# A change to a kernel

A Trainium2 kernel in raw Bass. Each change is traced through the code before it is run; then its result is given, and at the end why.

## The inputs

From the reference program:

~~~python
kernel_name = 'mk_seq_preln_d1_jaxref_r8_f6f91c'
~~~

The reference program's inputs, by name, type and shape:

~~~text
L0_attn_x: float32 [16, 256, 128]
L0_attn_Wd_q_w: float32 [128, 64]
L0_attn_Wd_q_b: float32 [64]
L0_attn_Wu_q_w: float32 [64, 128]
L0_attn_Wu_q_b: float32 [128]
L0_attn_Wq_r_w: float32 [64, 128]
L0_attn_Wq_r_b: float32 [128]
L0_attn_Wk_r_w: float32 [128, 128]
L0_attn_Wk_r_b: float32 [128]
L0_attn_Wd_kv_w: float32 [128, 64]
L0_attn_Wd_kv_b: float32 [64]
L0_attn_Wu_k_w: float32 [64, 128]
L0_attn_Wu_k_b: float32 [128]
L0_attn_Wu_v_w: float32 [64, 128]
L0_attn_Wu_v_b: float32 [128]
L0_attn_Wo_w: float32 [128, 128]
L0_attn_Wo_b: float32 [128]
L0_ffn_gate_w: float32 [128, 24]
L0_ffn_gate_b: float32 [24]
L0_ffn_w1: float32 [24, 128, 512]
L0_ffn_b1: float32 [24, 512]
L0_ffn_w2: float32 [24, 512, 128]
L0_ffn_b2: float32 [24, 128]
~~~

## The kernel

This version passes the check below. Parts that the changes do not touch are left out, as marked.

~~~python
from contextlib import ExitStack
import numpy as np
import concourse.bass as bass
from concourse import mybir
F32 = mybir.dt.float32
BF16 = mybir.dt.bfloat16
U32 = mybir.dt.uint32
I32 = mybir.dt.int32
ALU = mybir.AluOpType
ACT = mybir.ActivationFunctionType
AX = mybir.AxisListType
P = 128
NB, S, D = 16, 256, 128
H, HD = 16, 8
DQ = 64
NE, DF, TOPK = 24, 512, 2
FC = DF // P
QT = S // P
T = NB * S
NT = T // P
NG = 4
NQ = H // NG
NP = 3
VW = 32
KR = NP * NP * HD
SCALE = float(H + 2 * DQ) ** -0.5
EPS = 1e-5
REG = T + P
ROWW = D + 4
TILES = (TOPK * T + NE * (P - 1)) // P
UNROLL, SLOTS = 8, 8
TILES = -(-TILES // UNROLL) * UNROLL
CHUNKS = (2, 4, 4, 4, 4, 4, 4, 2, 2, 1, 1)
FIRST = tuple(sum(CHUNKS[:c]) for c in range(len(CHUNKS)))
NC = len(CHUNKS)
ON_PE = 8
assert sum(CHUNKS) == NT and max(CHUNKS[:ON_PE]) * D <= 512
EARLY = 24
FIRST_LOADS, AHEAD = 2, 4
assert (NB - 4) * S * TOPK - NE * (P - 1) >= EARLY * P and EARLY % UNROLL == 0
FIRST_PLAN, TAKEN, PLAN = 13, 16, 36
OUTSIDE = 2.0 * TOPK * T
BLANK = 16
C_ID = 0
C_COS = C_ID + P
C_SIN = C_COS + S
C_TRI = C_SIN + S
C_ONE = C_TRI + P
C_EXP = C_ONE + P
C_BASE = C_EXP + NE
C_PART = C_BASE + NE
C_LATE = C_PART + 1
NCONST = C_LATE + 1
W_D = 0
W_B = W_D + P
W_KR = W_B + 8
W_U = W_KR + 2 * P
W_O = W_U + 5 * P
W_G = W_O + P
W_B1 = W_G + NE
NW = W_B1 + NE * FC
R_O, R_G = 0, P
NR = R_G + NE
def by_dimension():
    return np.arange(D).reshape(H, HD).T.reshape(-1)
def by_tile():
    return np.arange(D).reshape(2, 2, NG, HD).transpose(0, 2, 1, 3).reshape(-1)
# ... lines 68 to 87 left out
def result_rows():
    p, t, k = np.ogrid[0:P, 0:NT, 0:TOPK]
    return (TOPK * (NT * p + t) + k).astype(np.uint32).reshape(P, NT * TOPK)
def build(nc, x_in, w_in, r_in, b2_in, w1_in, w2_in, c_in, rows_in, out):
    with ExitStack() as ctx:
        def sb(name, shape, dt=F32):
            return ctx.enter_context(nc.sbuf_tensor(name, shape, dt))
        def ps(name, shape):
            return ctx.enter_context(nc.psum_tensor(name, shape, F32))
        def sem(name):
            return ctx.enter_context(nc.semaphore(name))
        dispatched = nc.dram_tensor("dispatched", (P + NE * REG, ROWW), F32, kind="Internal").ap()
        weighed_out = nc.dram_tensor("weighed_out", (2, P, S), F32, kind="Internal").ap()
        inverse_out = nc.dram_tensor("inverse_out", (H, S), F32, kind="Internal").ap()
        parts_out = nc.dram_tensor("parts_out", (2, NP, D * S), BF16, kind="Internal").ap()
        results = nc.dram_tensor("results", (TOPK * T, D), F32, kind="Internal").ap()
# ... lines 104 to 107 left out
        w1 = sb("w1", [P, NE, DF + D])
        w2 = sb("w2", [P, NE, FC, D])
# ... lines 110 to 137 left out
        outT = sb("outT", [P, S])
        spread = w2[:, :, :, :].rearrange("p e c d -> p (e c d)")[:, 0:2 * H * S].bitcast(BF16).rearrange(
            "p (i z h s) -> p i z h s", i=2, z=2, h=H)
        qrows = [spread[:, i, 0, :, :] for i in range(2)]
# ... lines 142 to 177 left out
        tT = [work[:, 10 * S - (i + 1) * P:10 * S - i * P] for i in range(2)]
        w1s = [sb(f"w1s{i}", [P, DF + D])[:, :] for i in range(2)]
        w1s += [vm[i][:, :, :, :].rearrange("p t h f -> p (t h f)")[:, 0:DF + D] for i in range(2)]
        hT = [pr[i][:, :, 0, 0:P] for i in range(2)]
        yo = [pr[i // NG][:, i % NG, 1, 0:D] for i in range(SLOTS)]
# ... lines 183 to 196 left out
        def own_columns(i, first, n):
            v = vm[i][:, :, :, :]
            return bass.AP(tensor=v.tensor, offset=v.offset + first,
                           ap=[v.ap[0], [2 * VW, QT * H // 2], [VW + VW // 2, 2], [1, n]])
        ident = consts[:, C_ID:C_ID + P]
        mturn = pa[0:NP * NG * QT, 0:P]
        IN_USE = 2 * H * S // DF
        SPREAD = 16 * (NP + 1)
        HALF = H // 2
        ld_x0, ld_x1, ld_x2, ld_id, ld_t, ld_c, ld_wd, ld_w, ld_wo, ld_x, ld_r, ld_w1, ld_b2, ld_w2 = (sem(n) for n in (
            "ld_x0", "ld_x1", "ld_x2", "ld_id", "ld_t", "ld_c", "ld_wd", "ld_w", "ld_wo", "ld_x", "ld_r", "ld_w1", "ld_b2", "ld_w2"))
        lead_st = sem("lead_st")
        set_v, set_p, bias_st = sem("set_v"), sem("set_p"), sem("bias_st")
# ... lines 210 to 243 left out
        def wait(eng, s, value):
            if isinstance(value, int) and value <= 0:
                return
            eng.wait_ge(s, value)
        def known_count(eng, value):
            return value if isinstance(value, int) else eng.compute_val(value)
        def wait_apart(eng, s, value):
            if isinstance(value, int):
                wait(eng, s, value)
                return
            value = known_count(eng, value)
            eng.wait_ge(ld_c, 16)
            eng.wait_ge(s, value)
        def pipeline(eng, step):
            for b in range(4):
                step(b, b % 2)
            with eng.Fori(0, (NB - 8) // 2) as i:
                for odd in range(2):
                    step(i * 2 + (4 + odd), odd)
            for b in range(NB - 4, NB):
                step(b, b % 2)
# ... lines 265 to 275 left out
        def sent_before(m, s):
            return (m - s) * (QT * TOPK * 8)
        def chunk(c):
            first, n = FIRST[c] * TOPK * D, CHUNKS[c] * TOPK * D
            return w1[:, :, :].rearrange("p e f -> p (e f)")[:, first:first + n].rearrange("p (t k d) -> p t k d", t=CHUNKS[c], k=TOPK)
        def chunk_rows(c):
            return slice(FIRST[c], FIRST[c] + CHUNKS[c])
        def in_bank(c, i, n):
            return sum_banks[c][:, i * D:(i + n) * D]
        class Tile:
            def __init__(self, turn, k, ahead):
                self.n = turn * UNROLL + (k + ahead)
                self.round, self.slot = turn * (UNROLL // SLOTS) + (k + ahead) // SLOTS, (k + ahead) % SLOTS
                self.pair = self.slot % 2
                self.real = not isinstance(self.n, int) or 0 <= self.n < TILES
        def expert_of(eng, tile):
            return eng.value_load(table[0:1, 0, bass.ds(tile.n, 1)], min_val=0, max_val=NE - 1)
        class Held:
            def __init__(self, b):
                known = isinstance(b, int)
                self.attend, self.lead, self.project, self.prepare = (not known or b + i < NB for i in range(4))
                self.weigh, self.mix, self.route, self.send = (not known or 0 <= b - i < NB for i in (1, 2, 3, 4))
        def leading(b, s, q):
            return (b, s, q + 3) if q < 1 else (b + 1, 1 - s, q - 1)
        def turning(b, s, q):
            return (b, s, q + 2) if q < 2 else (b + 1, 1 - s, q - 2)
        def leads(held, q):
            return held.attend if q < 1 else held.lead
        def turns(held, q):
            return held.attend if q < 2 else held.lead
        def score_bank(h):
            return 1 if h == H - 1 else h % 3
        def last_of_bank(h):
            for back in range(1, H):
                if score_bank((h - back) % H) == score_bank(h):
                    return h - back
        block = ctx.enter_context(nc.Block())
        @block.sync
        def _(sp):
# ... lines 315 to 323 left out
            sp.dma_start(consts[:, C_TRI:NCONST], c_in[:, C_TRI:NCONST]).then_inc(ld_c, 16)
            sp.dma_start(brow[:, :], r_in.partition_broadcast(P)).then_inc(ld_r, 16)
            sp.dma_start(x_all[:, 4 * QT:NT, :], xv[:, 4 * QT:NT, :]).then_inc(ld_x, 16)
            sp.dma_start(rows[:, :, :], rows_in.rearrange("p (t k) -> p t k", t=NT)).then_inc(ld_x, 16)
            w1v = w1_in.rearrange("p (e f) -> p e f", e=NE)
            w2v = w2_in.rearrange("p (e c d) -> p e c d", e=NE, c=FC)
            def store_parts(m):
                done, read = known_count(sp, m + 1), known_count(sp, m * SPREAD)
                wait(sp, part3_done, done)
                for half in range(2):
                    wait(sp, spread_in[half], read)
                sp.dma_start(parts_out.rearrange("z i (p s) -> p (z i) s", s=S),
                             qkp[:, :, :, :].rearrange("p z i s -> p (z i) s")).then_inc(stored_parts, 16)
            def heads_of(half):
                return slice(half * HALF, (half + 1) * HALF), slice(half * HALF * S, (half + 1) * HALF * S)
            def spread_keys(m, s, half):
                stores, scored = known_count(sp, (m + 1) * 16), known_count(sp, (m - 2) * H + (half + 1) * HALF)
# ... lines 341 to 346 left out
            def spread_queries(s, half, parts):
                w = NP * HD
                hs, fs = heads_of(half)
                for i in parts:
                    sp.dma_start(qrows[s][w * i:w * (i + 1), hs, :],
                                 parts_out[0].rearrange("i (d f) -> d i f", d=HD)[:, :, fs]).then_inc(spread_in[half], 16)
            def spread_rows(m, s, half):
                spread_keys(m, s, half)
                spread_queries(s, half, range(NP))
            def add_maxima(m, s, j):
                turned = known_count(sp, m * NQ + (j + 1))
                wait(sp, mt_done, turned)
                sp.dma_start(qrows[s][KR:KR + NP, NG * j:NG * j + NG, :], mrow[j % 2][:, :]).then_inc(max_in[j], 16)
            def store_weighed(b):
                done, read = known_count(sp, b + 1), known_count(sp, b * 16)
                wait(sp, pv_done, done)
                wait(sp, nums_in, read)
                wait(sp, few_in, read)
                sp.dma_start(weighed_out.rearrange("r p s -> p r s"), weighed_sb[:, :, :]).then_inc(weighed_st, 16)
            def weighed_rows():
                return weighed_out.rearrange("r (c i x) s -> (r c i) (x s)", c=NG, i=2)
            def load_few(b):
                stores, stored_inv = known_count(sp, (b + 1) * 16), known_count(sp, b * 16)
                wait(sp, weighed_st, stores)
                wait(sp, inv_out, stored_inv)
                sp.dma_start(few[:, :], weighed_rows()[:, 0:S].rearrange("n (k w) -> n k w", k=HD)).then_inc(few_in, 16)
            def store_inverse(b):
                done, read = known_count(sp, b + 1), known_count(sp, b * 16)
                wait(sp, inv_st, done)
                wait(sp, sums_in, read)
                sp.dma_start(inverse_out.rearrange("n (k w) -> n k w", k=HD), few[:, :]).then_inc(inv_out, 16)
            def load_weighed(b):
                stores, used = known_count(sp, (b + 1) * 16), known_count(sp, b)
                wait(sp, weighed_st, stores)
                wait(sp, wo_full, used)
                sp.dma_start(outT[:, :], weighed_rows()[:, S:(HD + 1) * S]).then_inc(nums_in, 16)
                wait(sp, inv_out, stores)
                wait(sp, norm_st, used)
                sp.dma_start(sums[:, :], inverse_out[:, None, :].broadcast_to([H, HD, S])).then_inc(sums_in, 16)
            def last_step(b, s):
                store_weighed(b - 1)
                add_maxima(b, s, 2)
                load_few(b - 1)
                add_maxima(b, s, 3)
                store_inverse(b - 1)
                first_tiles()
                load_weighed(b - 1)
                for k in range(FIRST_LOADS, AHEAD):
                    load_tile(Tile(0, k, 0))
                store_weighed(b)
            def step(b, s):
                held = Held(b)
                known = isinstance(b, int)
                if known and b == NB - 1:
                    last_step(b, s)
                    return
                far = held.lead and not (known and b == 0)
                if far:
                    spread_keys(b + 1, 1 - s, 1)
                    spread_queries(1 - s, 1, range(1))
                if held.weigh:
                    store_weighed(b - 1)
                if held.attend:
                    add_maxima(*turning(b, s, 0))
                if far:
                    spread_queries(1 - s, 1, range(1, NP))
                if held.project and not (known and b < 2):
                    e = (b - 2) * (NE // (NB - 4))
                    sp.dma_start(w1[:, bass.ds(e, NE // (NB - 4)), 0:DF], w1v[:, bass.ds(e, NE // (NB - 4)), :]).then_inc(ld_w1, 16)
                if known and b < 2:
                    e = slice(b * NE // 2, (b + 1) * NE // 2)
                    sp.dma_start(w1[:, e, DF:DF + D], b2_in.partition_broadcast(P).rearrange("p (e d) -> p e d", e=NE)[:, e, :]
                                 ).then_inc(ld_b2, 16)
                if held.weigh:
                    load_few(b - 1)
                if held.attend:
                    add_maxima(*turning(b, s, 1))
                if held.weigh:
                    store_inverse(b - 1)
                if held.project:
                    store_parts(b + 2)
                if held.lead:
                    add_maxima(*turning(b, s, 2))
                if held.weigh:
                    load_weighed(b - 1)
                if held.project:
                    spread_rows(b + 2, s, 0)
                if held.lead:
                    add_maxima(*turning(b, s, 3))
                if known and b < 3:
                    unused_weights(b + 1)
                if not known or b < NE // 2:
                    if known and b == 0:
                        sp.wait_ge(blank_st, 1)
                    ahead = dispatched[bass.ds(b * (2 * REG), 2 * REG), :].rearrange("(e r) w -> e (r w)", e=2)[:, 0:P * ROWW]
                    sp.dma_start(ahead.rearrange("e (p f) -> p e f", p=BLANK),
                                 blank[:, None, :].broadcast_to([BLANK, 2, P // BLANK * ROWW])).then_inc(blank_out, 16)
            def unused_weights(n):
                es = slice(IN_USE + 2 * n, IN_USE + 2 * n + 2)
                sp.dma_start(w2[:, es, :, :], w2v[:, es, :, :]).then_inc(ld_w2, 16)
            def load_tile(t):
                first = sp.value_load(table[0:1, 1, bass.ds(t.n, 1)], min_val=0, max_val=NE * REG)
                wait(sp, ridx_done, t.n - (SLOTS - 1))
                sp.dma_start(tin[t.slot][:, :], dispatched[bass.ds(first, P), :]).then_inc(tile_in[t.slot], 16)
            def first_tiles():
                sp.wait_ge(table_done, 1)
                for i in range(2):
                    sp.wait_ge(sent[i], QT * TOPK * 16 * (NB - 4) // 2)
                for k in range(FIRST_LOADS):
                    load_tile(Tile(0, k, 0))
            def load_last(b):
                sp.wait_ge(weighed_st, (b + 1) * 16)
                sp.wait_ge(norm_st, b)
                sp.dma_start(sums[:, :], weighed_rows()[:, None, 0:S].broadcast_to([H, HD, S])).then_inc(sums_in, 16)
                sp.wait_ge(wo_full, b)
                sp.dma_start(outT[:, :], weighed_rows()[:, S:(HD + 1) * S]).then_inc(nums_in, 16)
            store_parts(0)
            sp.wait_ge(neg_st, 2)
            for half in range(2):
                spread_rows(0, 0, half)
            unused_weights(0)
            store_parts(1)
            add_maxima(0, 0, 0)
            sp.wait_ge(neg_st, 4)
            spread_rows(1, 1, 0)
            add_maxima(0, 0, 1)
            spread_rows(1, 1, 1)
            pipeline(sp, step)
            def finish_attention(n):
                if n == 6:
                    load_last(NB - 1)
            def late_tiles():
                sp.wait_ge(table_done, 2)
                for i in range(2):
                    sp.wait_ge(sent[i], QT * TOPK * 16 * NB // 2)
                sp.wait_ge(blank_out, 16 * (NE // 2))
            def step(turn, k):
                t = Tile(turn, k, 0)
                if not t.real:
                    return
                if isinstance(t.n, int):
                    finish_attention(t.n)
                if not isinstance(t.n, int) or t.n >= AHEAD:
                    load_tile(t)
            tile_pipeline(sp, step, late_tiles)
# ... lines 492 to 503 left out
        def _(pe):
# ... lines 505 to 512 left out
            def turn_max(b, s, q):
                m, s, j = turning(b, s, q)
                if q == 0:
                    wait(pe, sc_done, min(b - 2, NB - 2) if isinstance(b, int) else b - 2)
                elif q == 1:
                    wait(pe, x2_done, b - 1)
                elif q == 2:
                    wait(pe, rank_done, b - 1)
                else:
                    wait(pe, x2T_done, b - 1)
                wait(pe, split_done, m * NQ + (j + 1))
# ... lines 524 to 545 left out
            def out_bias():
                pe.wait_ge(vst_done, 2)
                nc.tensor.matmul(pb[:, 0:D], sums[:, 0:D], wts[:, W_O:W_O + P], start=True, stop=True).then_inc(obias_full, 1)
            def x_turned(b, bank):
                wait(pe, xn_done, b + 1)
                if not isinstance(b, int) or b > 1:
                    wait(pe, vst_done, b)
                for t in range(QT):
                    mm = nc.tensor.transpose(bank[:, t * P:(t + 1) * P], xn[:, t, :], ident)
                mm.then_inc(xT_full, 1)
            def compress(b, bank):
                wait(pe, xT_done, b + 1)
                nc.tensor.matmul(bank[:, 0:S], wts[:, W_D:W_D + P], xnT[:, :], start=True, stop=True).then_inc(ct_full, 1)
            def rotary(b, turned, full, bank):
                wq = W_U + (1 + turned) * P
                wk = W_KR + turned * P
                nc.tensor.matmul(bank[:, 0:S], wts[:, wq:wq + P], ct[:, :], start=True, stop=True)
                nc.tensor.matmul(bank[:, S:2 * S], wts[:, wk:wk + P], xnT[:, :], start=True, stop=True).then_inc(full, 1)
            def keys(turned, bank):
                wk = W_KR + turned * P
                nc.tensor.matmul(bank[:, S:2 * S], wts[:, wk:wk + P], xnT[:, :], start=True, stop=True)
            def queries(turned, full, bank):
                wq = W_U + (1 + turned) * P
                nc.tensor.matmul(bank[:, 0:S], wts[:, wq:wq + P], ct[:, :], start=True, stop=True).then_inc(full, 1)
            def keep_warm(n, bank):
                for _ in range(n):
                    nc.tensor.matmul(bank[:, 0:S], one16[:, :], one16[:, None, :].broadcast_to([P, S // P, P]), start=True, stop=True)
            def plain(b, bank):
                nc.tensor.matmul(bank[:, 0:S], wts[:, W_U:W_U + P], ct[:, :], start=True, stop=True)
                nc.tensor.matmul(bank[:, S:2 * S], wts[:, W_U + 3 * P:W_U + 4 * P], ct[:, :], start=True, stop=True).then_inc(qk_full, 1)
            def values(b, bank):
                for t in range(QT):
                    mm = nc.tensor.matmul(bank[:, t * P:(t + 1) * P], ct[:, t * P:(t + 1) * P],
                                          wts[:, W_U + 4 * P:W_U + 5 * P], start=True, stop=True)
                mm.then_inc(v_full, 1)
            def after_turn(m, j):
                wait(pe, mt_done, m * NQ + (j + 1))
            def project_out(b, bank):
                wait(pe, norm_st, b + 1)
                wait(pe, sc_done, min(b, NB - 2) if isinstance(b, int) else b)
                for t in range(QT):
                    mm = nc.tensor.matmul(bank[:, t * P:(t + 1) * P], outT[:, t * P:(t + 1) * P],
                                          wts[:, W_O:W_O + P], start=True, stop=True)
                mm.then_inc(wo_full, 1)
            def x2_turned(b, s, bank):
                wait(pe, xn2_done, b + 1)
                wait(pe, rank_done, min(b + 1, NB - 1) if isinstance(b, int) else b + 1)
                for t in range(QT):
                    mm = nc.tensor.transpose(bank[:, t * P:(t + 1) * P], pay[s][:, t, 0, 0:D], ident)
                mm.then_inc(x2T_full, 1)
            def gate(b, bank):
                wait(pe, x2T_done, b + 1)
                for t in range(QT):
                    mm = nc.tensor.matmul(bank[:, t * NE:(t + 1) * NE], xn2T[:, t * P:(t + 1) * P],
                                          wts[:, W_G:W_G + NE], start=True, stop=True)
                mm.then_inc(gate_full, 1)
            def rank(b):
                wait(pe, chosen_done, b + 1)
                wait(pe, x2_done, min(b + 2, NB - 2) if isinstance(b, int) else b + 2)
                w = QT * NE
                nc.tensor.matmul(pa[:, 0:w], tri16[:, :], chosen[:, :, :].rearrange("p t e -> p (t e)"),
# ... lines 607 to 619 left out
            def step(b, s):
                held = Held(b)
                for h in range(H):
# ... lines 623 to 628 left out
                    if g == 2 and turns(held, q):
                        turn_max(b, s, q)
                    if h == 5 and held.mix and not held.lead:
                        after_turn(b, 2)
                        project_out(b - 2, pa)
# ... lines 634 to 636 left out
                    if h == 13 and held.mix:
                        if held.lead:
                            after_turn(b + 1, 0)
                        else:
                            pe.wait_ge(table_done, 1)
                        x2_turned(b - 2, s, pa)
# ... lines 643 to 645 left out
                    if q > 0 and g == 1 and held.attend:
                        for t in range(QT):
                            weigh(b, s, q - 1, t)
                    if held.project:
                        if h == 0:
                            wait(pe, r1_done, b + 3)
# ... lines 652 to 666 left out
                    if held.mix:
                        if h == 4 and held.lead:
                            after_turn(b, 2)
                            project_out(b - 2, pa)
                        elif h == 14 and not held.lead:
                            gate(b - 2, pa)
                    if held.route:
                        if h == 0:
                            after_turn(b, 1)
                            gate(b - 3, pa)
                    if not held.prepare and h in (8, 10, 12):
                        wait(pe, vst_done, NB)
                        keep_warm(2 + 3 * (h - 8) // 2, pb)
                    if not held.project and h in (0, 3, 6) and held.lead:
                        keep_warm(8 - 3 * (h // 6), pb)
                    if not held.lead and q > 0:
                        keep_warm(2, pb)
                    if isinstance(b, int) and b == NB - 1 and h == 10:
                        turn_plan(FIRST_PLAN, pa, rank_done, NB - 2)
            pe.wait_ge(set_v, 1)
# ... lines 687 to 741 left out
            def finish_attention(n):
                if n == 1:
                    pe.wait_ge(ld_w2, 16 * 12)
                elif n == 2:
                    pe.wait_ge(rank_done, NB - 1)
# ... lines 747 to 766 left out
            def turn_tile(t):
                wait(pe, tile_in[t.slot], (t.round + 1) * 16)
                nc.tensor.transpose(tps[t.pair][:, 0:P], tin[t.slot][:, 0:D], ident).then_inc(tT_full, 1)
            def hidden(t):
                wait(pe, tT_done, t.n + 1)
                for c in range(FC):
                    mm = nc.tensor.matmul(hps[t.pair][:, :, :].rearrange("p a s -> p (a s)")[:, c * P:(c + 1) * P],
                                          w1s[t.slot % 4][:, c * P:(c + 1) * P], tT[t.pair], start=True, stop=True)
                mm.then_inc(h_full, 1)
            def result(t, e):
                wait(pe, gelu_done, t.n + 1)
                wait(pe, y_done, t.n - 1)
                for c in range(FC):
                    mm = nc.tensor.matmul(yps[t.pair][:, 0, 0:D], hT[t.pair][:, c, :],
                                          w2[:, bass.ds(e, 1), c, :].rearrange("p o d -> p (o d)"), start=(c == 0), stop=(c == FC - 1))
                mm.then_inc(y_full, 1)
            def tile_step(turn, k):
                after, now, before = Tile(turn, k, 1), Tile(turn, k, 0), Tile(turn, k, -1)
                if isinstance(now.n, int):
                    finish_attention(now.n)
                if before.real:
                    e = expert_of(pe, before)
                late = isinstance(now.n, int) and now.n == EARLY - 1
                if after.real and not late:
                    turn_tile(after)
                if now.real:
# ... lines 793 to 809 left out
        def _(act):
            def exponents(b, h):
                if h % NG == 0:
                    wait(act, pv_full, b * H + (h - NG))
                wait(act, s2_full, b * H + (h + 1))
                nc.scalar.activation(pr[h // NG % 2][:, h % NG, :, :], score_banks[score_bank(h)][:, :, :], ACT.Exp,
                                     scale=SCALE).then_inc(exp_done, 1)
            def take_maxima(m, j):
                wait(act, mt_full, m * NQ + (j + 1))
                if j < 2:
                    wait(act, max_in[j + 2], m * 16)
                else:
                    wait(act, max_in[j - 2], (m + 1) * 16)
                nc.scalar.copy(mrow[j % 2][:, :], mturn).then_inc(mt_done, 1)
            def first_part(b):
                wait(act, qk_done, b + 1)
                wait(act, stored_parts, b * 16)
                nc.scalar.copy(qkp[:, :, 0, :], qk[:, :].rearrange("p (z s) -> p z s", z=2)).then_inc(part1_done, 1)
            def second_part(b):
                wait(act, rest_done, b + 1)
                nc.scalar.copy(qkp[:, :, 1, :], rest[:, :].rearrange("p (z s) -> p z s", z=2)).then_inc(part2_done, 1)
            def take_xT(b, bank):
                wait(act, xT_full, b + 1)
                nc.scalar.copy(xnT[:, :], bank[:, 0:S]).then_inc(xT_done, 1)
            def take_ct(b, bank):
                wait(act, ct_full, b + 1)
                nc.scalar.activation(ct[:, :], bank[:, 0:S], ACT.Identity, bias=wts[:, W_B:W_B + 1]).then_inc(ct_done, 1)
            def take_weighted(b):
                wait(act, pv_full, (b + 1) * H)
                wait(act, weighed_st, b * 16)
                nc.scalar.copy(weighed_sb[:, :, :], pv[:, :, :]).then_inc(pv_done, 1)
            def take_values(b, bank):
                wait(act, v_full, b + 1)
                wait(act, v_done, b)
                nc.scalar.copy(vst[:, :, :], bank[:, 0:S].rearrange("p (t d) -> p t d", t=QT)).then_inc(vst_done, 1)
            def normalise_x(b, t):
                act.wait_ge(shift1_st, 2 * (b // 3) if isinstance(b, int) else 10)
                wait_apart(act, xT_full, b)
                last = nc.scalar.activation(xn[:, t, :], x_all[:, bass.ds(b * QT + t, 1), :].rearrange("p o d -> p (o d)"),
                                            ACT.Identity, bias=shift1[:, bass.ds(b * QT + t, 1)],
                                            scale=rstd1[:, bass.ds(b * QT + t, 1)])
                if t == QT - 1:
                    last.then_inc(xn_done, 1)
            def normalise_rows(b, s, t):
                if t == 0:
                    wait_apart(act, sent[s], sent_before(b, s))
                wait_apart(act, shift_st, (b + 1) * 2)
                last = nc.scalar.activation(pay[s][:, t, :, 0:D], x_all[:, bass.ds(b * QT + t, 1), :].broadcast_to([P, TOPK, D]),
                                            ACT.Identity, bias=shift2[:, t:t + 1], scale=rstd2[:, t:t + 1])
                if t == QT - 1:
                    last.then_inc(xn2_done, 1)
            def take_x2T(b, bank):
                wait(act, x2T_full, b + 1)
                nc.scalar.copy(xn2T[:, :], bank[:, 0:S]).then_inc(x2T_done, 1)
            def step(b, s):
                held = Held(b)
                for h in range(H):
                    q, g = divmod(h, NG)
                    if g == 3 and turns(held, q):
                        m, _, j = turning(b, s, q)
                        take_maxima(m, j)
                    if held.project and h == 7:
                        take_values(b + 2, pb)
                    if held.attend:
                        exponents(b, h)
                    if isinstance(b, int) and b == NB - 1:
                        if g == 3:
                            freed_weights(q)
                        elif h in (0, 1, 5, 9):
                            first_weights((0, 1, 5, 9).index(h))
                    if held.prepare:
                        if h < QT:
                            normalise_x(b + 3, h)
                        elif h == 9:
                            take_xT(b + 3, pb)
                        elif h == 10:
                            take_ct(b + 3, pb)
                    if held.project:
                        if h == 5:
                            first_part(b + 2)
                        elif h == 8:
                            second_part(b + 2)
                    if held.weigh and h == 2:
                        take_weighted(b - 1)
                    if held.mix:
                        if 10 <= h < 10 + QT:
                            normalise_rows(b - 2, s, h - 10)
                        elif h == 13:
                            take_x2T(b - 2, pa)
            def first_weights(j):
                es = slice(2 * j, 2 * j + 2)
                act.wait_ge(s2_full, (NB - 1) * H)
                act.dma_start(w2[:, es, :, :], w2_in.rearrange("p (e c d) -> p e c d", e=NE, c=FC)[:, es, :, :]).then_inc(ld_w2, 16)
            def freed_weights(j):
                es = slice(8 + j, 13 + j, 4)
                act.wait_ge(s2_full, (NB - 1) * H + NG * (j + 1))
                act.dma_start(w2[:, es, :, :], w2_in.rearrange("p (e c d) -> p e c d", e=NE, c=FC)[:, es, :, :]).then_inc(ld_w2, 16)
            act.wait_ge(ld_id, 16)
            nc.scalar.copy(ident16[:, :], ident).then_inc(id_done, 1)
            take_xT(0, pb)
            act.wait_ge(ld_wd, 16)
            take_ct(0, pb)
            act.wait_ge(v_full, 1)
            take_xT(1, pm)
            take_values(0, pb)
            first_part(0)
            take_ct(1, pm)
            second_part(0)
            first_part(1)
            take_values(1, pm)
            second_part(1)
            take_xT(2, pb)
            take_ct(2, pb)
            act.wait_ge(ld_wo, 16)
            take_maxima(0, 0)
            take_maxima(0, 1)
            pipeline(act, step)
            last, s = NB - 1, (NB - 1) % 2
            take_weighted(last)
            act.wait_ge(ld_c, 16)
            nc.scalar.activation(warm[:, :], consts[:, C_ONE:C_ONE + 1], ACT.Gelu)
            act.wait_ge(table_done, 1)
            def finish_attention(n):
                if n == 4:
                    normalise_rows(last - 1, 1 - s, 0)
                elif n == 5:
                    normalise_rows(last - 1, 1 - s, 1)
                elif n == 6:
# ... lines 938 to 944 left out
            def late_tiles():
                act.wait_ge(table_done, 2)
            def tile_step(turn, k):
                t = Tile(turn, k, 0)
                if not t.real:
                    return
                if isinstance(t.n, int):
                    finish_attention(t.n)
                e = expert_of(act, t)
                wait(act, h_full, t.n + 1)
                for c in range(FC):
                    last = nc.scalar.activation(hT[t.pair][:, c, :], hps[t.pair][:, :, :].rearrange("p a s -> p (a s)")[:, c * P:(c + 1) * P],
                                                ACT.Gelu, bias=wts[:, bass.ds(e * FC + (W_B1 + c), 1)])
                last.then_inc(gelu_done, 1)
            tile_pipeline(act, tile_step, late_tiles)
# ... lines 960 to 970 left out
        def _(dve):
            def maximum(m, s, j, g):
                h = NG * j + g
                wait(dve, s1_full, m * H + (h + 1))
                if g == 0:
                    wait(dve, split_done, m * NQ + (j - 1))
                nc.vector.tensor_reduce(mx[j % 2][:, g, :], s1[h % 2][:, :, :], AX.X, ALU.max).then_inc(max_done, 1)
            def stats_x(first, last):
                for t in range(first, last):
                    nc.vector.bn_stats(st1[:, t, :], x_all[:, t, :]).then_inc(ln1_st, 1)
                dve.wait_ge(ln1_st, first + last)
                for t in range(first, last):
                    nc.vector.bn_aggr(mv1[:, t, :], st1[:, t, :]).then_inc(ln1_st, 1)
            def normalise_x(b):
                dve.wait_ge(rstd1_st, 2 * (b + 1))
                wait(dve, xT_full, b)
                for t in range(QT):
                    last = nc.vector.tensor_scalar(xn[:, t, :], x_all[:, bass.ds(b * QT + t, 1), :].rearrange("p o d -> p (o d)"),
                                                   mv1[:, bass.ds(b * QT + t, 1), 0:1].rearrange("p o d -> p (o d)"),
                                                   rstd1[:, bass.ds(b * QT + t, 1)], ALU.subtract, ALU.mult)
                last.then_inc(xn_done, 1)
            def take_rotary(b, full, turn, col, done, free, bank):
                wait(dve, full, b + 1)
                wait(dve, turn_st, (b - 1) * 2)
                if free:
                    wait(dve, qk_done, b)
                nc.vector.tensor_tensor(turn.rearrange("p (i s) -> p i s", i=2), bank[:, :].rearrange("p (i s) -> p i s", i=2),
                                        consts[:, None, col:col + S].broadcast_to([P, 2, S]), ALU.mult).then_inc(done, 1)
            def take_qk(b, bank):
                wait(dve, qk_full, b + 1)
                wait(dve, turn_st, b * 2)
                wait(dve, rest_done, b)
                nc.vector.tensor_tensor(qk[:, :], bank[:, :], turn1[:, :], ALU.add).then_inc(qk_done, 1)
# ... lines 1004 to 1011 left out
            def leave(b):
                wait(dve, qk_done, b + 1)
                wait(dve, part1_done, b + 1)
                wait(dve, part3_done, b)
                nc.vector.tensor_tensor(rest[:, :].rearrange("p (z s) -> p z s", z=2), qk[:, :].rearrange("p (z s) -> p z s", z=2),
                                        qkp[:, :, 0, :], ALU.subtract).then_inc(rest_done, 1)
            def third_part(b):
                wait(dve, rest_done, b + 1)
                wait(dve, part2_done, b + 1)
                nc.vector.tensor_tensor(qkp[:, :, 2, :], rest[:, :].rearrange("p (z s) -> p z s", z=2),
                                        qkp[:, :, 1, :], ALU.subtract).then_inc(part3_done, 1)
            def invert_sums(b):
                wait(dve, few_in, (b + 1) * 16)
                nc.vector.reciprocal(few[:, :], few[:, :]).then_inc(inv_st, 1)
            def normalise_out(b):
                wait(dve, nums_in, (b + 1) * 16)
                wait(dve, sums_in, (b + 1) * 16)
                nc.vector.tensor_tensor(outT[:, :], outT[:, :], sums[:, :], ALU.mult).then_inc(norm_st, 1)
            def take_out(b, bank):
                wait(dve, wo_full, b + 1)
                wait(dve, xb_done, b + 1)
                xs = x_all[:, bass.ds(b * QT, QT), :]
                nc.vector.tensor_tensor(xs, bank[:, 0:S].rearrange("p (t d) -> p t d", t=QT), xs, ALU.add).then_inc(x2_done, 1)
            def row_stats(b):
                wait_apart(dve, x2_done, b + 1)
                for t in range(QT):
                    nc.vector.bn_stats(st2[:, t, :], x_all[:, bass.ds(b * QT + t, 1), :].rearrange("p o d -> p (o d)")).then_inc(ln2_st, 1)
            def row_means(b):
                wait_apart(dve, ln2_st, b * 2 * QT + QT)
                for t in range(QT):
                    nc.vector.bn_aggr(mv2[:, t, :], st2[:, t, :]).then_inc(ln2_st, 1)
            TOP = 7
            def gate_scores(b, bank):
                wait(dve, gate_full, b + 1)
                nc.vector.tensor_tensor(sc[:, :, :], bank[:, 0:QT * NE].rearrange("p (t e) -> p t e", t=QT),
                                        brow[:, None, R_G:R_G + NE].broadcast_to([P, QT, NE]), ALU.add).then_inc(sc_done, 1)
            def best_scores(b):
                wait_apart(dve, sc_done, b + 1)
                for t in range(QT):
                    nc.vector.max(top8[:, t, :], sc[:, t, :]).then_inc(top_st, 1)
            def best_experts(b):
                wait_apart(dve, top_st, b * TOP + 2)
                for t in range(QT):
                    nc.vector.max_index(arg8[:, t, :], top8[:, t, :], sc[:, t, :]).then_inc(top_st, 1)
                nc.vector.tensor_copy(top_all[:, bass.ds(b * QT, QT), :], top8[:, :, 0:TOPK]).then_inc(top_st, 1)
            def expert_numbers(b):
                wait(dve, top_st, b * TOP + 5)
                nc.vector.tensor_copy(argf[:, :, :], arg8[:, :, 0:TOPK]).then_inc(top_st, 1)
            def mark(b):
                wait(dve, top_st, b * TOP + 6)
                nc.vector.tensor_tensor(oh[:, :, :], argf[:, :, :].rearrange("p t k -> p (t k)")[:, :, None].broadcast_to([P, QT * TOPK, NE]),
                                        consts[:, None, C_EXP:C_EXP + NE].broadcast_to([P, QT * TOPK, NE]), ALU.is_equal).then_inc(top_st, 1)
            def mark_tokens(b):
                wait(dve, top_st, (b + 1) * TOP)
                wait(dve, rank_full, b)
                ov = oh[:, :, :].rearrange("p (t k) e -> p t k e", k=TOPK)
                nc.vector.tensor_tensor(chosen[:, :, :], ov[:, :, 0, :], ov[:, :, 1, :], ALU.add).then_inc(chosen_done, 1)
            POS = 3
            def next_rows(b, s):
                wait(dve, rank_full, b + 1)
                wait(dve, rank_done, b + 1)
                nc.vector.tensor_tensor(rk[s][:, :, :], pa[:, 0:(QT + 1) * NE].rearrange("p (t e) -> p t e", e=NE),
                                        rk[1 - s][:, QT:QT + 1, :].broadcast_to([P, QT + 1, NE]), ALU.add).then_inc(rank_done, 1)
            def choose_rows(b, s):
                wait(dve, rank_done, b + 2)
                nc.vector.tensor_tensor(ohrk[:, :, :].rearrange("p (t k) e -> p t k e", k=TOPK),
                                        oh[:, :, :].rearrange("p (t k) e -> p t k e", k=TOPK),
                                        rk[s][:, 0:QT, None, :].broadcast_to([P, QT, TOPK, NE]), ALU.mult).then_inc(pos_st, 1)
            def sum_rows(b):
                wait(dve, pos_st, b * POS + 1)
                nc.vector.tensor_reduce(posf[:, :], ohrk[:, :, :], AX.X, ALU.add).then_inc(pos_st, 1)
            def place(b, s):
                wait(dve, pos_st, b * POS + 2)
                wait_apart(dve, sent[s], sent_before(b, s))
                nc.vector.tensor_copy(pos[s][:, :], posf[:, :]).then_inc(pos_st, 1)
            links = [0]
            def link(ins):
                links[0] += 1
                ins.then_inc(plan_st, 1)
                dve.wait_ge(plan_st, links[0])
            def take_tile(t):
                wait(dve, tT_full, t.n + 1)
                nc.vector.tensor_copy(tT[t.pair], tps[t.pair][:, 0:P]).then_inc(tT_done, 1)
                wait(dve, tile_out[t.slot], t.round * 16)
                index = tin[t.slot][:, D:D + 1].bitcast(U32)
                if isinstance(t.n, int) and t.n < EARLY:
                    nc.vector.tensor_copy(ridx[t.slot][:, :], index).then_inc(ridx_done, 1)
                else:
                    nc.vector.tensor_tensor(ridx[t.slot][:, :], index, useless[:, bass.ds(t.n, 1)], ALU.add).then_inc(ridx_done, 1)
            def take_weights(t, e):
                wait(dve, y_done, t.n - 3)
                nc.vector.tensor_copy(w1s[t.slot % 4], w1[:, bass.ds(e, 1), :].rearrange("p o f -> p (o f)")).then_inc(w1_done, 1)
            def take_result(t):
                wait(dve, y_full, t.n + 1)
                nc.vector.tensor_tensor(yo[t.slot], yps[t.pair][:, 0, 0:D], w1s[t.slot % 4][:, DF:DF + D], ALU.add).then_inc(y_done, 1)
            def early_counts(h):
                full = rk[(NB - 5) % 2][:, QT, :]
# ... lines 1109 to 1131 left out
                elif h == 13:
                    dve.wait_ge(table_done, 1)
                    dve.wait_ge(ld_b2, 32)
                    dve.wait_ge(ld_w1, 16 * (NB - 4))
                    t = Tile(0, 0, 0)
                    take_weights(t, expert_of(dve, t))
# ... lines 1138 to 1140 left out
            def sum_counts(tiles):
                link(nc.vector.tensor_tensor_scan(count[:, 2, :], consts[:, C_ONE:C_ONE + NE], tiles, 0.0, ALU.mult, ALU.add))
            def pass_counts(part):
                link(nc.vector.tensor_scalar(past[:, 0, :], count[:, 2, :], consts[:, part:part + 1], None, ALU.is_le))
            def weigh_counts(tiles):
                link(nc.vector.tensor_tensor(past[:, 1, :], past[:, 0, :], tiles, ALU.mult))
            def sum_places():
                link(nc.vector.tensor_reduce(place_[:, 2:4], past[:, :, :], AX.X, ALU.add))
            def expert_place():
                link(nc.vector.tensor_scalar(place_[:, 0:1], place_[:, 2:3], float(NE - 1), None, ALU.min))
            def first_place():
                link(nc.vector.tensor_scalar(place_[:, 2:3], place_[:, 2:3], float(REG), float(P), ALU.mult, ALU.add))
            def row_place():
                link(nc.vector.scalar_tensor_tensor(place_[:, 1:2], place_[:, 3:4], float(P), place_[:, 2:3], ALU.mult, ALU.add))
            def bound_place():
                link(nc.vector.tensor_scalar(place_[:, 1:2], place_[:, 1:2], float(NE * REG), None, ALU.min))
            def step(b, s):
                held = Held(b)
                for h in range(H):
                    q, g = divmod(h, NG)
                    if isinstance(b, int) and b < 4 and h in (2, 5, 8):
                        m = 4 + 3 * b + h // 3
                        stats_x(m * QT, (m + 1) * QT)
                    if leads(held, q):
                        m, ms, j = leading(b, s, q)
                        maximum(m, ms, j, g)
                    if held.route and h == 1:
                        gate_scores(b - 3, pa)
                    if held.project:
                        if h == 1:
                            take_rotary(b + 2, r2_full, turn2, C_SIN, r2_done, False, pb)
                        elif h == 4:
                            take_qk(b + 2, pb)
                    if held.prepare and h == 14:
                        take_rotary(b + 3, r1_full, turn1, C_COS, r1_done, True, pb)
                    if held.weigh and h == 10:
                        invert_sums(b - 1)
                    if held.mix:
                        if h == 3:
                            normalise_out(b - 2)
                        elif h == 5:
                            take_out(b - 2, pa)
                        elif h == 6:
                            row_stats(b - 2)
                        elif h == 7:
                            row_means(b - 2)
                        elif h == 15 and not held.lead:
                            gate_scores(b - 2, pa)
                    if held.route:
                        if h == 2:
                            best_scores(b - 3)
                        elif h == 3:
                            best_experts(b - 3)
                        elif h == 4:
                            expert_numbers(b - 3)
                        elif h == 6:
                            mark(b - 3)
                        elif h == 7:
                            mark_tokens(b - 3)
                        elif h == 9:
                            next_rows(b - 3, 1 - s)
                        elif h == 11:
                            choose_rows(b - 3, 1 - s)
                        elif h == 12:
                            sum_rows(b - 3)
                        elif h == 13:
                            place(b - 3, 1 - s)
                    if isinstance(b, int) and b == NB - 1:
                        early_counts(h)
# ... lines 1210 to 1270 left out
            def invert_part(b, i):
                dve.wait_ge(sums_in, (b + 1) * 16)
                half = sums[:, i * S // 2:(i + 1) * S // 2]
                nc.vector.reciprocal(half, half).then_inc(inv_all, 1)
            def limits():
                dve.wait_ge(rank_done, NB + 1)
                link(nc.vector.tensor_scalar(limit[:, :], rk[s][:, QT, :], float(-P), None, ALU.add))
            def limit_place():
                link(nc.vector.scalar_tensor_tensor(own[:, :], consts[:, C_BASE:C_BASE + NE], place_[:, 2:3], limit[:, :],
                                                    ALU.is_equal, ALU.mult))
                link(nc.vector.tensor_reduce(own_limit[:, 0:1], own[:, :], AX.X, ALU.add))
                link(nc.vector.tensor_tensor(own_limit[:, 1:2], place_[:, 1:2], own_limit[:, 0:1], ALU.subtract))
                link(nc.vector.tensor_scalar(spread_over, ident, own_limit[:, 1:2], None, ALU.mult))
                link(nc.vector.tensor_tensor(place_[:, 1:2], place_[:, 1:2], own_limit[:, 0:1], ALU.min))
# ... lines 1285 to 1416 left out
        def _(pool):
            def deviation(mv, ve, rstd, done, before):
                n = ve.shape[1]
                nc.gpsimd.tensor_tensor(ve, mv, powers[:, 1, 0:n], ALU.add).then_inc(done, 1)
                wait(pool, done, before + 1)
                nc.gpsimd.tensor_tensor(rstd, ve, powers[:, 0, 0:n], ALU.pow).then_inc(done, 1)
# ... lines 1423 to 1449 left out
            def leave(b):
                wait(pool, part1_done, b + 1)
                wait(pool, part3_done, b)
                nc.gpsimd.tensor_tensor(rest[:, :].rearrange("p (z s) -> p z s", z=2), qk[:, :].rearrange("p (z s) -> p z s", z=2),
                                        qkp[:, :, 0, :], ALU.subtract).then_inc(rest_done, 1)
            def add_out_bias(b):
                wait_apart(pool, xn_done, b + 1)
                xs = x_all[:, bass.ds(b * QT, QT), :]
                nc.gpsimd.tensor_tensor(xs, xs, brow[:, None, R_O:R_O + D].broadcast_to([P, QT, D]), ALU.add).then_inc(xb_done, 1)
            def add_biases(b):
                wait(pool, r1_done, b + 1)
                nc.gpsimd.tensor_tensor(turn1[:, :], turn1[:, :], biasqk[:, :, :].rearrange("p i s -> p (i s)"),
                                        ALU.add).then_inc(turn_st, 1)
            def sum_turns(b):
                wait(pool, r2_done, b + 1)
                wait(pool, turn_st, b * 2 - 1)
                nc.gpsimd.tensor_tensor(turn1[:, :], turn1[:, :], turn2[:, :], ALU.add).then_inc(turn_st, 1)
            def third_part(b):
                wait(pool, part2_done, b + 1)
                nc.gpsimd.tensor_tensor(qkp[:, :, 2, :], rest[:, :].rearrange("p (z s) -> p z s", z=2),
                                        qkp[:, :, 1, :], ALU.subtract).then_inc(part3_done, 1)
            def give_values(b, s):
                wait_apart(pool, vst_done, b + 1)
                wait_apart(pool, pv_full, (b - 1) * H)
                nc.gpsimd.tensor_copy(own_columns(s, 1, HD),
                                      vst[:, :, :].rearrange("p t (n i d) -> p (t n) i d", n=H // 2, i=2)).then_inc(v_done, 1)
            def give_rows(b, s):
                wait_apart(pool, xn2_done, b + 1)
                nc.gpsimd.tensor_copy(pay[s][:, :, :, D].bitcast(U32),
                                      rows[:, bass.ds(b * QT, QT), :]).then_inc(idx_done, 1)
            def send_one(b, s, t, k):
                if t == 0 and k == 0:
# ... lines 1482 to 1487 left out
            def send(b, s, t):
                if t == 0:
                    give_rows(b, s)
                for k in range(TOPK):
                    send_one(b, s, t, k)
            def step(b, s):
                held = Held(b)
                if held.attend:
                    split_maxima(*turning(b, s, 0)[::2])
                if held.send:
                    send_one(b - 4, s, 0, 1)
                if held.project:
                    sum_turns(b + 2)
                if held.lead:
                    give_values(b + 1, 1 - s)
                if held.send:
                    send_one(b - 4, s, 1, 0)
                if held.attend:
                    split_maxima(*turning(b, s, 1)[::2])
                if held.send:
                    send_one(b - 4, s, 1, 1)
                if held.project:
                    leave(b + 2)
                if held.lead:
                    split_maxima(*turning(b, s, 2)[::2])
                if held.mix:
                    deviation_rows(b - 2)
                if held.project:
                    third_part(b + 2)
                if held.route:
                    give_rows(b - 3, 1 - s)
                if isinstance(b, int) and b < 4:
                    deviation_x((4 + 3 * b) * QT, (7 + 3 * b) * QT, 8 + 2 * b, 2 + 2 * b)
                if held.lead:
                    split_maxima(*turning(b, s, 3)[::2])
                if held.project:
                    add_out_bias(b + 2)
                if held.route:
                    send_one(b - 3, 1 - s, 0, 0)
                if held.prepare:
                    add_biases(b + 3)
            def minus_one(i, half):
                hs = slice(half * HALF, (half + 1) * HALF)
                nc.gpsimd.memset(spread[64:96, i, 1, hs, :].rearrange("p h s -> p (h s)"), -1.0).then_inc(neg_st, 1)
# ... lines 1532 to 1591 left out
def kernel(**inputs):
# ... lines 1593 to 1596 left out
    def turned(w):
        return w.reshape(*w.shape[:-1], D // 2, 2)[..., ::-1].reshape(w.shape)
    def col(v):
        return v.reshape(-1, 1)
    def heads(w):
        return w[..., by_dimension()]
# ... lines 1603 to 1612 left out
    w1 = a["ffn_w1"].transpose(1, 0, 2).reshape(P, NE * DF)
    w2 = a["ffn_w2"].reshape(NE, FC, P, D).transpose(2, 0, 1, 3).reshape(P, NE * FC * D)
# ... lines 1615 to 1618 left out
    aps = [nc.dram_tensor("in_" + k, v.shape, mybir.dt.from_np(v.dtype), kind="ExternalInput").ap() for k, v in arrays.items()]
    out = nc.dram_tensor("out", (P, NT * D), F32, kind="ExternalOutput").ap()
# ... lines 1621 to 1625 left out
~~~

## The check

Each version is built for the chip and then run in the instruction-level simulator with its race detector on. The run must end, and the outputs must be finite and agree with the reference within bounds. A version can fail by a data race, a semaphore race, a deadlock, NaN or inf, wrong values, a read of memory that it has not written, or a refusal by the build. The simulator fills memory that was never written with NaN and refuses most reads of bytes that still belong to an earlier tile. The race detector takes semaphore waits and drains, with what follows from them, as order. Queue order serves between TensorE's matmuls and transposes, except in the row-tile case below; on another engine it does not order a compute instruction's write after an earlier compute instruction's read, whatever the distance. It also counts as data races, when nothing orders them, two engines on one PSUM bank and 32-partition quadrant, reads included; two matmuls from different row tiles of one tiling mode into one bank and quadrant; and two Pool instructions in which different Q7 cores both read or both write the same 16 partitions, the cores being counted from each operand's start partition. A wait on an engine's compute instruction covers its earlier compute instructions. Most reads of SBUF or PSUM bytes last written under another tensor's name are refused, padding included.

## Change 1, to the kernel above

~~~diff
--- before.py
+++ after.py
@@ -410,13 +410,6 @@
                     add_maxima(*turning(b, s, 0))
                 if far:
                     spread_queries(1 - s, 1, range(1, NP))
-                if held.project and not (known and b < 2):
-                    e = (b - 2) * (NE // (NB - 4))
-                    sp.dma_start(w1[:, bass.ds(e, NE // (NB - 4)), 0:DF], w1v[:, bass.ds(e, NE // (NB - 4)), :]).then_inc(ld_w1, 16)
-                if known and b < 2:
-                    e = slice(b * NE // 2, (b + 1) * NE // 2)
-                    sp.dma_start(w1[:, e, DF:DF + D], b2_in.partition_broadcast(P).rearrange("p (e d) -> p e d", e=NE)[:, e, :]
-                                 ).then_inc(ld_b2, 16)
                 if held.weigh:
                     load_few(b - 1)
                 if held.attend:
@@ -433,8 +426,6 @@
                     spread_rows(b + 2, s, 0)
                 if held.lead:
                     add_maxima(*turning(b, s, 3))
-                if known and b < 3:
-                    unused_weights(b + 1)
                 if not known or b < NE // 2:
                     if known and b == 0:
                         sp.wait_ge(blank_st, 1)
@@ -861,6 +852,19 @@
             def take_x2T(b, bank):
                 wait(act, x2T_full, b + 1)
                 nc.scalar.copy(xn2T[:, :], bank[:, 0:S]).then_inc(x2T_done, 1)
+            def load_weights(b):
+                known, n = isinstance(b, int), NE // (NB - 4)
+                if known and b < 2:
+                    e = slice(b * NE // 2, (b + 1) * NE // 2)
+                    act.dma_start(w1[:, e, DF:DF + D], b2_in.partition_broadcast(P).rearrange("p (e d) -> p e d", e=NE)[:, e, :]
+                                  ).then_inc(ld_b2, 16)
+                else:
+                    e = (b - 2) * n
+                    act.dma_start(w1[:, bass.ds(e, n), 0:DF], w1_in.rearrange("p (e f) -> p e f", e=NE)[:, bass.ds(e, n), :]
+                                  ).then_inc(ld_w1, 16)
+                if known and b < 3:
+                    es = slice(IN_USE + 2 * (b + 1), IN_USE + 2 * (b + 1) + 2)
+                    act.dma_start(w2[:, es, :, :], w2_in.rearrange("p (e c d) -> p e c d", e=NE, c=FC)[:, es, :, :]).then_inc(ld_w2, 16)
             def step(b, s):
                 held = Held(b)
                 for h in range(H):
@@ -889,6 +893,8 @@
                             first_part(b + 2)
                         elif h == 8:
                             second_part(b + 2)
+                        elif h == 9:
+                            load_weights(b)
                     if held.weigh and h == 2:
                         take_weighted(b - 1)
                     if held.mix:
~~~

### Trace

1. The hunks, in order.
 - SP `step`, first hunk: removes the `w1[..., 0:DF]` load (+16 on `ld_w1`) for project steps with b >= 2, and the two `w1[..., DF:DF+D]` bias loads (+16 on `ld_b2`) for b = 0, 1.
 - SP `step`, second hunk: removes `unused_weights(b + 1)` for b < 3 (w2 experts, +16 on `ld_w2`).
 - ACT helper hunk: adds `load_weights(b)`, which issues the same three kinds of DMA from `act`.
 - ACT `step` hunk: calls it under `held.project` at h == 9.
 No buffer, bank or semaphore is added, so no space sum is needed.

2. Trip counts. `held.project` is `not known or b + 2 < NB`, so it holds for b = 0 to 13. `pipeline` gives b = 0, 1, 2, 3 as ints, then i = 0 to 3 with b = 2i + 4 + odd, that is 4 to 11, then ints 12 to 15. On ACT, b = 0 takes the slice 0:12 and b = 1 takes 12:24, so `ld_b2` ends at 32. For b = 2 the else branch has e = 0, n = 24 // 12 = 2. For b = 7, e = 10. For b = 13, e = 22, covering experts 22 and 23. That is twelve loads, so `ld_w1` ends at 192. DVE waits `dve.wait_ge(ld_b2, 32)` and `dve.wait_ge(ld_w1, 16 * (NB - 4))`, which is 192. The counts agree.

3. Are the branches the same for a loop b? `known and b < 2` is False without evaluating the comparison, so the w1 load is taken; `known and b < 3` is False too. The old SP guard `held.project and not (known and b < 2)` selected the same set. For b = 2, both the w1 load and the w2 load are issued, as before. Nothing is skipped or doubled.

4. w2 indices. IN_USE = 2 * 16 * 256 // 512 = 16. b = 0 loads 18:20, b = 1 loads 20:22, b = 2 loads 22:24. `unused_weights(0)` still stands in the SP prologue and loads 16:18, with its local function and `w2v` still defined. ACT's `first_weights` loads 0:8 in four DMAs, and `freed_weights(j)` loads experts 8 + j and 12 + j in four. The sum is 1 + 3 + 4 + 4 = 12 DMAs, 192, equal to `pe.wait_ge(ld_w2, 16 * 12)`. That count closes.

5. Can a wait be met by the wrong increments? The Trainium skill's DMA page warns that an intermediate semaphore value does not tell which bytes landed, and that two DMAs in flight on one semaphore can fill each other's count. Several `ld_w1` DMAs may be in flight together, from ACT now. The printed waits ask for the whole totals: 32, 192 and 192. A total can be met only when every contributing DMA has posted all 16, so no partial set meets them. `ld_w2` collects from the SP and ACT queues, but the full total needs no order between the two.

6. Does a moved write now meet an earlier user of the bytes? Experts 18 to 23 of w2 start at flat column 18 * 512 = 9216; `spread` ends at 2 * H * S = 8192. No overlap with the query and key rows that SP, Pool and PE still use. For w1, the loads write columns 0:DF and the bias loads DF:DF+D of each expert, which are disjoint; two experts per trip are disjoint between trips. The declarations in lines 110 to 137 are left out; any other view on w1 there is not shown, and the printed `chunk` view is for the end.

7. Did the old place on SP carry waits that protected w1? At b = 0 it followed `add_maxima(*turning(0, 0, 0))`, which is m = 0, j = 2, waiting `mt_done` >= 3. On ACT, `take_maxima(0, 2)` runs at h = 3 of b = 0 and the load sits at h = 9. `exponents(0, 9)` has waited `s2_full` >= 10 before it. So the new issue point lies behind the instruction that satisfied the old SP wait; ACT's strict FIFO does not by itself make a DMA wait for engine completion. Does any w1 access depend on that? The printed lines show no w1 read before `take_weights`, so there is nothing that such an order would have to protect.

8. Readers of w1. The first is `take_weights(t, ...)` at h == 13 of b = 15 on DVE, directly after the waits on `table_done`, `ld_b2` and `ld_w1`. Both regions of all 24 experts are written by then under the name w1. PE reads w2 in `result`, whose first use, before.n = 0, comes at now.n = 1, and `finish_attention(1)` holds the `ld_w2` wait; `tile_step` calls it first. The readers are ordered by completion semaphores, not by the issuing queue.

9. Reuse of w1 as `chunk` storage. These later writes are in left-out lines. Would they have leaned on SP queue order after the w1 loads? Queue order does not order two DMA writes to the same bytes, so the order must come from a semaphore, for example by a chain through a reader. DVE has waited for the full `ld_w1` before copying weights, and a wait on its later increments covers its earlier instructions. That chain starts at the semaphore, whichever engine issued the DMA.

10. Deadlock. `load_weights` contains no wait, so ACT cannot block on it by a semaphore. The last load is at b = 13, h = 9, in ACT's program; reaching it requires only the waits ACT already had. DVE's wait for it is in b = 15, h == 13. ACT's b = 13 trip cannot need DVE's b = 15, h = 13: its exponents follow scores of head 13 * 16 + 9, well before. `first_weights` in b = 15 stays behind these loads on the queue. No cycle appears. SP loses only issue work; the blank stores keep `sp.wait_ge(blank_st, 1)`.

11. Legality. ACT is an HWDGE issuer, and the skill ties casts and accumulation to Pool; w1, w2 and the biases are F32 into F32 tiles, with no transpose. The partition dimension is 128 on both sides and the last dim is contiguous: 512 floats per expert, 128 for biases, 1024 for two w2 experts. Per DMA the descriptors are a few per partition, far under 65,535 per engine. The dynamic `bass.ds(e, n)` has e as an ACT loop expression, since b comes from `eng.Fori` with eng = act; ACT already indexes `x_all` with `bass.ds(b * QT + t, 1)`. The operand forms match those SP used.

12. Names and placement. `w1_in`, `b2_in`, `w2_in` are parameters of `build`, and `w1`, `w2`, `IN_USE` and the semaphores are its locals, visible in the ACT closure. `e` and `es` are locals of the helper, and nothing printed in ACT rebinds w1. The `elif h == 9` extends the `held.project` chain (5, 8), separate from the `held.prepare` chain whose h == 9 is `take_xT`. Neighbours at h = 9 are `exponents(b, 9)`, `take_xT(b + 3, pb)`, and next `take_ct`; none touches w1 or w2 experts 18 and up. The moved DMAs share no bytes with them.

13. Weighing. No fault found in counts, indices, order or operands. The riskiest new access is the loop-indexed w1 write from ACT; it is closed by `dve.wait_ge(ld_w1, 16 * (NB - 4))`, which needs all twelve completions. The remaining uncertainty is in the left-out declarations and the chunk loads. The forecast is that the moved loads change only the issuing queue and timing, and that the version passes.

Verdict before the run: it passes the check (chance of passing: 88 in 100).

### Result

The version passed the check. It also gave the right result on a Trainium2 chip.

## Why change 1 passed

A near version deadlocked:

~~~text
DeadlockException: Deadlock detected!
simulate(): machine quiescent with 5 timeline(s) still parked — deadlock:
  The program has branches, so an instruction said to be still to come may never run.
  Core 0: DVE is stuck at I-9364 (TensorLoad, kernel.py:292): ld_w1 (Sem111) is 176 and must be >= 192. Everything found on this core that adds to it has run; ACT I-6279 (DMACopy, kernel.py:863) is the last in program order.
  Core 0: ACT is stuck at I-12098 (FusedRegOps, just before kernel.py:961): h_full (Sem214) is 0 and must be >= 1. PE I-3528 (Matmult, kernel.py:764) would add 1, but comes 11 instructions after I-3514, where PE is stuck; 39 more instructions would add to it.
[cut]
~~~

From that version to this one:

~~~diff
--- before.py
+++ after.py
@@ -887,5 +887,4 @@
                         elif h == 9:
                             take_xT(b + 3, pb)
-                            load_weights(b)
                         elif h == 10:
                             take_ct(b + 3, pb)
@@ -895,4 +894,6 @@
                         elif h == 8:
                             second_part(b + 2)
+                        elif h == 9:
+                            load_weights(b)
                     if held.weigh and h == 2:
                         take_weighted(b - 1)
~~~

The easiest place to break was the trip count of the moved loads. DVE waits `dve.wait_ge(ld_w1, 16 * (NB - 4))`, which is 192, so exactly twelve w1 loads must run. In this version the call stands under `if held.project`, as `elif h == 9`. `Held` sets project from b + 2 < NB, so it holds for b = 0 to 13. Trips 0 and 1 load the biases, and trips 2 to 13 give twelve w1 loads of two experts each, the last with e = 22.

The near version called `load_weights(b)` beside `take_xT(b + 3, pb)`, under `if held.prepare`, which needs b + 3 < NB and so holds only for b = 0 to 12. Trips 2 to 12 give eleven loads, or 176, and experts 22 and 23 are never loaded. The message says exactly this: DVE is stuck with `ld_w1` at 176 where 192 is needed, and everything that adds to it has run. ACT's stop on `h_full` is likely a consequence.

The rule comes from the code and the message: a wait on a total needs every increment to be issued. The readers are then ordered by completion semaphores, as the Trainium skill's DMA page requires, so changing the issuing queue loses no order.

The trace in hindsight. The forecast was right. Step 2 decided it: it counted `held.project` for b = 0 to 13 and twelve w1 loads, 192, against DVE's wait. Step 12 also placed the new `elif` in the project chain, apart from the `held.prepare` chain, which is the very difference from the near version. Step 9 rested on left-out lines for the later chunk writes, and step 13 kept the left-out declarations as a doubt; the simulator pass settles both for the check, and the chip run gave the right result.

To carry over. When DMA issues move to another engine's step under a different pipeline-stage guard, count the trips on which that guard holds and multiply by the increment, then compare the total with the consumer's fixed wait.
